# A change to a kernel

A Trainium2 kernel in Tile for eight cores. Each change is traced through the code before it is run; then its result is given, and at the end why.

## The reference

~~~python
import numpy as np
import jax
import jax.numpy as jnp
def _softmax(x, axis=-1):
    return jax.nn.softmax(x, axis=axis)
def _gelu(x):
    return jax.nn.gelu(x, approximate=True)
def _silu(x):
    return jax.nn.silu(x)
def _sigmoid(x):
    return jax.nn.sigmoid(x)
def _layernorm(x, axis=-1, eps=1e-05):
    m = jnp.mean(x, axis=axis, keepdims=True)
    v = jnp.var(x, axis=axis, keepdims=True)
    return (x - m) / jnp.sqrt(v + eps)
def _scatter_add(tgt, idx, src, axis=0):
    return tgt.at[idx].add(src)
def _segment_sum(src, seg, n):
    return jax.ops.segment_sum(src, seg, n)
kernel_name = 'mk_sandwich_d1_jaxref_r4_b61a87'
def setup_float32(seed: int=0):
    np.random.seed(seed)
    _w = jnp.asarray
    def _L0_attn_setup():
        import jax, jax.numpy as jnp
        import numpy as np
        N_IN = 256
        KSIZE = 31
        PAD_L = 30
        HEADS = 16
        key = jax.random.key(0)
        k1, k2 = jax.random.split(key)
        B, T, C = (2, 512, N_IN)
        x = jax.random.normal(k1, (B, T, C), dtype=jnp.float32)
        w_lin = jax.random.normal(k2, (HEADS * KSIZE, C), dtype=jnp.float32) * (1.0 / np.sqrt(C))
        return {'x': x, 'w_lin': w_lin}
    _L0_attn_in = _L0_attn_setup()
    def _L0_ffn_setup():
        import jax, jax.numpy as jnp
        import numpy as np
        HIDDEN = 256
        MOE_FF = 128
        SHARED_FF = 704
        NUM_EXPERTS = 16
        TOP_K = 2
        NORM_TOPK = True
        key = jax.random.key(0)
        ks = jax.random.split(key, 8)
        s = 0.02
        return {'layer_input': jax.random.normal(ks[0], (1, 512, HIDDEN), dtype=jnp.float32), 'gate_w': jax.random.normal(ks[1], (NUM_EXPERTS, HIDDEN), dtype=jnp.float32) * s, 'w_gate_up': jax.random.normal(ks[2], (NUM_EXPERTS, HIDDEN, 2 * MOE_FF), dtype=jnp.float32) * s, 'w_down': jax.random.normal(ks[3], (NUM_EXPERTS, MOE_FF, HIDDEN), dtype=jnp.float32) * s, 'shared_w_gate': jax.random.normal(ks[4], (SHARED_FF, HIDDEN), dtype=jnp.float32) * s, 'shared_w_up': jax.random.normal(ks[5], (SHARED_FF, HIDDEN), dtype=jnp.float32) * s, 'shared_w_down': jax.random.normal(ks[6], (HIDDEN, SHARED_FF), dtype=jnp.float32) * s, 'shared_gate_w': jax.random.normal(ks[7], (1, HIDDEN), dtype=jnp.float32) * s}
    _L0_ffn_in = _L0_ffn_setup()
    _d = {'L0_attn_x': _L0_attn_in['x'], 'L0_attn_w_lin': _L0_attn_in['w_lin'], 'L0_ffn_gate_w': _L0_ffn_in['gate_w'], 'L0_ffn_w_gate_up': _L0_ffn_in['w_gate_up'], 'L0_ffn_w_down': _L0_ffn_in['w_down'], 'L0_ffn_shared_w_gate': _L0_ffn_in['shared_w_gate'], 'L0_ffn_shared_w_up': _L0_ffn_in['shared_w_up'], 'L0_ffn_shared_w_down': _L0_ffn_in['shared_w_down'], 'L0_ffn_shared_gate_w': _L0_ffn_in['shared_gate_w']}
    _x0 = _d['L0_attn_x']
    _d['L0_attn_x'] = jax.random.normal(jax.random.fold_in(jax.random.key(0), 1), (4, 2048, 256), dtype=_x0.dtype)
    del _x0
    return _d
def reference_float32(L0_attn_x, L0_attn_w_lin, L0_ffn_gate_w, L0_ffn_w_gate_up, L0_ffn_w_down, L0_ffn_shared_w_gate, L0_ffn_shared_w_up, L0_ffn_shared_w_down, L0_ffn_shared_gate_w):
    def _L0_attn_ref(x, w_lin):
        import jax, jax.numpy as jnp
        import numpy as np
        N_IN = 256
        KSIZE = 31
        PAD_L = 30
        HEADS = 16
        B, T, C = x.shape
        H, K, P = (HEADS, KSIZE, PAD_L)
        R = C // H
        w = jnp.einsum('btc,fc->btf', x, w_lin).reshape(B, T, H, K)
        w = jax.nn.softmax(w.astype(jnp.float32), axis=-1).astype(x.dtype)
        w = w.transpose(0, 2, 1, 3)
        t_idx = jnp.arange(T)[:, None]
        s_idx = jnp.arange(T)[None, :]
        kidx = s_idx - t_idx + P
        mask = (kidx >= 0) & (kidx < K)
        kidx_c = jnp.clip(kidx, 0, K - 1)
        we = jnp.take_along_axis(w, jnp.broadcast_to(kidx_c, (B, H, T, T)), axis=-1)
        we = jnp.where(mask, we, jnp.zeros((), dtype=we.dtype))
        xh = x.reshape(B, T, H, R).transpose(0, 2, 1, 3)
        out = jnp.einsum('bhts,bhsr->bhtr', we, xh)
        return out.transpose(0, 2, 1, 3).reshape(B, T, C)
    def _L0_ffn_ref(layer_input, gate_w, w_gate_up, w_down, shared_w_gate, shared_w_up, shared_w_down, shared_gate_w):
        import jax, jax.numpy as jnp
        import numpy as np
        HIDDEN = 256
        MOE_FF = 128
        SHARED_FF = 704
        NUM_EXPERTS = 16
        TOP_K = 2
        NORM_TOPK = True
        B, S, D = layer_input.shape
        x = layer_input.reshape(-1, D)
        N = x.shape[0]
        shared = jax.nn.silu(x @ shared_w_gate.T) * (x @ shared_w_up.T) @ shared_w_down.T
        shared = shared * jax.nn.sigmoid(x @ shared_gate_w.T)
        logits = x @ gate_w.T
        probs = jax.nn.softmax(logits.astype(jnp.float32), axis=-1)
        rw, sel = jax.lax.top_k(probs, TOP_K)
        if NORM_TOPK:
            rw = rw / rw.sum(axis=-1, keepdims=True)
        rw = rw.astype(x.dtype)
        combine = jnp.zeros((N, NUM_EXPERTS), x.dtype).at[jnp.arange(N)[:, None], sel].set(rw)
        gu = jnp.einsum('nd,edf->nef', x, w_gate_up)
        g, h = jnp.split(gu, 2, axis=-1)
        h = jax.nn.silu(g) * h
        expert_out = jnp.einsum('nef,efd,ne->nd', h, w_down, combine)
        out = expert_out + shared
        return out.reshape(B, S, D)
    x = L0_attn_x
    x = x + _layernorm(_L0_attn_ref(_layernorm(x, axis=-1), L0_attn_w_lin), axis=-1)
    x = x + _layernorm(_L0_ffn_ref(_layernorm(x, axis=-1), L0_ffn_gate_w, L0_ffn_w_gate_up, L0_ffn_w_down, L0_ffn_shared_w_gate, L0_ffn_shared_w_up, L0_ffn_shared_w_down, L0_ffn_shared_gate_w), axis=-1)
    return x
_drawn_inputs = setup_float32
def setup_float32(seed=0):
    import zlib
    import numpy as np
    out = dict(_drawn_inputs(seed))
    spreads = {}
    factors = {}
    for name, (base, spread) in spreads.items():
        noise = np.random.default_rng([zlib.crc32(name.encode()), seed]).standard_normal(out[name].shape)
        drawn = base * np.exp(spread * noise) if base else spread * noise
        out[name] = jnp.asarray(drawn.astype(out[name].dtype))
    for name, factor in factors.items():
        out[name] = (out[name] * factor).astype(out[name].dtype)
    return out
def setup_inputs():
    return {k: jnp.asarray(v).astype(jnp.bfloat16) for k, v in setup_float32(0).items()}
def reference(**inputs):
    out = reference_float32(**{k: v.astype(jnp.float32) for k, v in inputs.items()})
    return jax.tree.map(lambda v: v.astype(jnp.bfloat16), out)
~~~

## The kernel

This version passes the check below. Parts that the changes do not touch are left out, as marked.

~~~python
import ml_dtypes
import numpy as np
import concourse.bass as bass
import concourse.tile as tile
from concourse import mybir
from concourse.libnrt import (
    PhysicalAddress,
    get_dma_mask_from_physical,
    logical_to_physical_core_id,
)
from contextlib import ExitStack
BF = mybir.dt.bfloat16
HF = mybir.dt.float16
F32 = mybir.dt.float32
AF = mybir.ActivationFunctionType
OP = mybir.AluOpType
AX = mybir.AxisListType
NT = 8
CT = 2
NCH = NT // CT
N = CT * 128
H, K, R = 16, 31, 16
ROW = 272
SKR = 1026
# ... lines 25 to 30 stand in the diff
def sub(ap, off, dims):
    return bass.AP(ap.tensor, ap.offset + off, [list(ap.ap[0])] + [list(d) for d in dims])
def kernel(tc: tile.TileContext, ins: dict, outs: list) -> None:
    nc = tc.nc
    x = ins["L0_attn_x"][:].flatten_outer_dims()
    w_lin = ins["L0_attn_w_lin"][:]
    gate_w = ins["L0_ffn_gate_w"][:]
    w_gu = ins["L0_ffn_w_gate_up"][:]
    w_dn = ins["L0_ffn_w_down"][:]
    sw_g = ins["L0_ffn_shared_w_gate"][:]
    sw_u = ins["L0_ffn_shared_w_up"][:]
    sw_d = ins["L0_ffn_shared_w_down"][:]
    sgw = ins["L0_ffn_shared_gate_w"][:]
    out = outs[0][:].flatten_outer_dims()
    flags_np = np.repeat((np.arange(8) % 2).astype(np.float32), 32).reshape(256, 1)
# ... lines 46 to 51 stand in the diff
    with ExitStack() as st:
        P = lambda name, bufs, **kw: st.enter_context(tc.tile_pool(name=name, bufs=bufs, **kw))
        const = P("const", 1)
        big = P("big", 1)
        wk = P("wk", 3)
        small = P("small", 6)
        psA = P("psA", 2, space=bass.MemoryType.PSUM)
        psG = P("psG", 4, space=bass.MemoryType.PSUM)
        psC = P("psC", 2, space=bass.MemoryType.PSUM)
        land = big.tile([128, 8, NT, 256], BF, name="land")
        cc = st.enter_context(
            tc.collective(replica_groups=[list(range(8))], shared_outs=[land[:]], sems=NCH)
# ... lines 64 to 66 left out
        idb = const.tile([128, 128], BF, name="idb")
        idh = const.tile([128, 128], HF, name="idh")
        wl = const.tile([124, 4, 256], BF, name="wl")
        xt = [big.tile([128, n, 256], BF, name=f"xt{i}") for i, n in enumerate((2, 3, 3))]
        XT = [xt[0][:, 0, :], xt[0][:, 1, :]] + [xt[1][:, i, :] for i in range(3)] + [xt[2][:, i, :] for i in range(3)]
        xh = const.tile([32, 256], BF, name="xh")
        fl = const.tile([32, 1], F32, name="fl")
        nc.scalar.dma_start(idb[:], idb_t[:])
        nc.scalar.dma_start(wl[:], w_lin.rearrange("(i f) c -> f i c", f=124))
        nc.scalar.dma_start(idh[:], idh_t[:])
        xsrc = x[bass.ds(pid * 1024, 1024), :].rearrange("(t p) c -> p t c", p=128)
# ... lines 78 to 82 left out
        mhalf = const.tile([128, CT], F32, name="mhalf")
        nc.gpsimd.memset(mhalf[:], -0.5)
        Ep = [big.tile([128, SKR], HF, name=f"Ep{i}") for i in range(NW)]
        xw = [big.tile([128, 4, 2, 136], HF, name=f"xw{i}") for i in range(NW)]
        dum = const.tile([128, 2], F32, name="dum")
        xnp = [big.tile([128, ROW], HF, name=f"xnp{g}") for g in range(NT)]
        xnh = const.tile([32, ROW], HF, name="xnh")
        def ones_view(ap):
            return sub(ap, 16, [[17, 16]])
        nc.vector.memset(ones_view(xnh[:]), 1.0)
        for g in range(NT):
            nc.vector.memset(ones_view(xnp[g][:]), 1.0)
        for i in range(NW):
            nc.gpsimd.memset(Ep[i][:], 0.0)
            nc.vector.memset(xw[i][:], 0.0)
        gw = const.tile([17, 256], BF, name="gw")
        swg = const.tile([128, 6, 256], BF, name="swg")
        swu = const.tile([128, 6, 256], BF, name="swu")
        swd = const.tile([128, 2, 704], BF, name="swd")
        wgu = [big.tile([128, 4, 2, 256], BF, name=f"wgu{q}") for q in range(4)]
        wdn = [big.tile([128, 4, 256], BF, name=f"wdn{q}") for q in range(4)]
        for tl, src in ((swg, sw_g), (swu, sw_u)):
            nc.scalar.dma_start(tl[:, 0:5, :], src[0:640, :].rearrange("(i f) c -> f i c", f=128))
        nc.scalar.activation(dum[:, 0:1], mhalf[:, 0:1], AF.Exp)
        for tl, src in ((swg, sw_g), (swu, sw_u)):
# ... lines 108 to 115 stand in the diff
            weight_loads.append(lambda q=q: nc.sync.dma_start(
                wdn[q][:], w_dn[q * 4:q * 4 + 4].rearrange("e f d -> f e d")))
        def next_load(k=1):
            for _ in range(k):
                if weight_loads:
                    weight_loads.pop(0)()
        wlT = const.tile([128, 2, 8, K, 2], BF, name="wlT")
        for c in range(2):
            ps = psA.tile([128, 4 * 124], BF, name="ps_wl", tag="a")
            for i in range(4):
                nc.tensor.transpose(ps[:, i * 124:(i + 1) * 124], wl[:, i, c * 128:(c + 1) * 128], idb[0:124, 0:124])
            nc.scalar.copy(
                sub(wlT[:], c * K * H, [[1, 2], [2 * K, 8], [2, K]]),
                ps[:].rearrange("p (a h k) -> p a h k", a=2, k=K),
            )
        def rstd_of(mv, n, parts=128):
            rs = small.tile([128, CT], F32, name="rs", tag="rs", bufs=20)
            ve = small.tile([128, CT], F32, name="ve", tag="ve")
            nc.vector.tensor_scalar(
                out=ve[:parts, 0:n], in0=mv[:parts, 0:n, 1], scalar1=EPS, scalar2=None, op0=OP.add)
            nc.gpsimd.tensor_tensor(
                out=rs[:parts, 0:n], in0=ve[:parts, 0:n], in1=mhalf[:parts, 0:n], op=OP.pow)
            return rs
        def bn(src, parts=128):
            s6 = small.tile([128, 6], F32, name="s6", tag="s6")
            nc.vector.bn_stats(out=s6[:parts], in_=src)
            return s6
        def neg_mr(mv, rs, parts=128):
            nb = small.tile([128, 1], F32, name="nb", tag="nb")
            nc.vector.scalar_tensor_tensor(
                out=nb[:parts], in0=mv, scalar=-1.0, in1=rs, op0=OP.mult, op1=OP.mult)
            return nb
# ... lines 148 to 154 stand in the diff
            s6 = bn(xh[:], 32)
            mvh = small.tile([128, 1, 2], F32, name="mvh", tag="mvh")
            nc.vector.bn_aggr(out=mvh[:32, 0, :], in_=s6[:32])
            A["h"] = (mvh, rstd_of(mvh, 1, 32))
        def window_view(ap):
            return sub(ap, 0, [[136, 2], [17, 8], [1, 16]])
        def halo_norm():
            mvh, rsh = A["h"]
            nc.vector.tensor_mul(rsh[:32, 0:1], rsh[:32, 0:1], fl[:])
            nc.vector.tensor_scalar(
                out=window_view(xnh[:]), in0=xh[:].rearrange("p (a h r) -> p a h r", a=2, h=8),
                scalar1=mvh[:32, 0, 0:1], scalar2=rsh[:32, 0:1], op0=OP.subtract, op1=OP.mult,
            )
            nc.sync.dma_start(xnd[0:32, :], xnh[:])
        def A_stats(t):
            s6 = bn(XT[t])
            yield
            mv = small.tile([128, 1, 2], F32, name="mv1", tag="mv1")
            nc.vector.bn_aggr(out=mv[:, 0, :], in_=s6[:])
            A[t] = (mv, rstd_of(mv, 1))
        def A_norm(t):
            mv, rs = A[t]
            xn = wk.tile([128, 256], HF, name="xn", tag="xn")
            nc.vector.tensor_scalar(
                out=xn[:], in0=XT[t], scalar1=mv[:, 0, 0:1], scalar2=rs[:, 0:1],
                op0=OP.subtract, op1=OP.mult,
            )
            nb = neg_mr(mv[:, 0, 0:1], rs[:, 0:1])
# ... lines 183 to 186 left out
            nc.scalar.copy(xT[:], pt[:])
            nc.scalar.activation(
                window_view(xnp[t][:]), XT[t].rearrange("p (a h r) -> p a h r", a=2, h=8),
                AF.Identity, scale=rs[:, 0:1], bias=nb[:],
            )
            lg = psG.tile([128, 8, K, 2], F32, name="lg", tag="g")
# ... lines 193 to 201 left out
        BAND = {}
        def xw_read(t):
            for a in range(2):
                nc.sync.dma_start(
                    xw[t % NW][a:128:2, :, a, :],
                    bass.AP(xnd, t * 128 * ROW + a * 136, [[ROW, 64], [32 * ROW, 4], [1, 136]]),
                )
        def A_soft(t):
            lg = A.pop(t)
            mx = small.tile([128, 8, 2], F32, name="mx", tag="mx")
            nc.vector.tensor_reduce(
# ... lines 213 to 219 stand in the diff
            yield
            E = Ep[t % NW]
            nc.scalar.activation(
# ... lines 223 to 229 stand in the diff
        def B1(t):
# ... lines 231 to 237 stand in the diff
            bT = B[t]
            cps = psA.tile([128, 8, 2, 17], F32, name="cps", tag="a")
            for q in range(4):
                for hp in range(8):
                    nc.tensor.matmul(
                        cps[32 * q:32 * q + 32, hp, :, :].rearrange("p a r -> p (a r)"),
                        bT[:, hp, 32 * q:32 * q + 32],
                        xw[t % NW][:, q, :, 17 * hp:17 * hp + 17],
                        start=True, stop=True,
                    )
            rz = small.tile([128, 8, 2], F32, name="rz", tag="rz")
            nc.vector.reciprocal(rz[:], cps[:, :, :, 16])
            at = wk.tile([128, 256], F32, name="at", tag="at")
            nc.vector.tensor_tensor(
                out=at[:].rearrange("p (a h r) -> p a h r", a=2, h=8),
                in0=cps[:].rearrange("p h a r -> p a h r")[:, :, :, 0:16],
                in1=rz[:].rearrange("p h a -> p a h").unsqueeze(3).to_broadcast([128, 2, 8, 16]),
                op=OP.mult,
            )
            B[t] = at
        def B3(t):
            at = B[t]
            s6 = bn(at[:])
            mv = small.tile([128, 1, 2], F32, name="mva", tag="mva")
            nc.vector.bn_aggr(out=mv[:, 0, :], in_=s6[:])
            rs = rstd_of(mv, 1)
            B[t] = (at, mv, rs)
        def B4(t):
            at, mv, rs = B[t]
            c, tt = t // CT, t % CT
            nc.vector.scalar_tensor_tensor(
                out=y[t][:], in0=at[:], scalar=rs[:, 0:1], in1=XT[t], op0=OP.mult, op1=OP.add,
            )
            s6 = bn(y[t][:])
            nc.vector.tensor_mul(shift[c][:, tt:tt + 1], mv[:, 0, 0:1], rs[:, 0:1])
            mv2 = small.tile([128, 1, 2], F32, name="mv2", tag="mv2")
            nc.vector.bn_aggr(out=mv2[:, 0, :], in_=s6[:])
            B[t] = (mv2, rstd_of(mv2, 1))
# ... lines 276 to 290 stand in the diff
            pr = psA.tile([128, 17], F32, name="pr", tag="a")
            for a in range(2):
                nc.tensor.matmul(
# ... lines 294 to 338 stand in the diff
        sdT = const.tile([128, 6, 256], BF, name="sdT")
        def wt_gate():
            ps = psC.tile([128, 2, 32], BF, name="ps_g", tag="acc")
            for c in range(2):
                nc.tensor.transpose(ps[:, c, 0:17], gw[:, c * 128:(c + 1) * 128], idb[0:17, 0:17])
            yield
            nc.scalar.copy(gwT[:], ps[:, :, 0:17])
        def wt_gu(src, dst, c):
            ps = psC.tile([128, 704], BF, name="ps_s", tag="acc")
            for i in range(6):
                n = 128 if i < 5 else 64
                nc.tensor.transpose(ps[:, i * 128:i * 128 + n], src[0:n, i, c * 128:(c + 1) * 128], idb[0:n, 0:n])
            yield
            nc.scalar.copy(dst[:, c, :], ps[:])
        def wt_d(c):
            ps = psC.tile([128, 6, 128], BF, name="ps_d", tag="acc")
            for i in range(6):
                n = 128 if i < 5 else 64
                nc.tensor.transpose(ps[0:n, i, :], swd[:, c, i * 128:i * 128 + n], idb[:])
            yield
            nc.scalar.copy(sdT[:, 0:5, c * 128:(c + 1) * 128], ps[:, 0:5, :])
            nc.scalar.copy(sdT[0:64, 5, c * 128:(c + 1) * 128], ps[0:64, 5, :])
        pend = []
        ACC = {}
        def gu(ps_, lhs, c, m, n):
            for a in range(2):
                nc.tensor.matmul(ps_[0:n, m, :], lhs(a), xn2T[c][:, a, :], start=(a == 0), stop=(a == 1))
        def down(key, h, m, w, n, first, last):
            acc = ACC[key]
            for t in range(CT):
                nc.tensor.matmul(
                    acc[:, t, :], h[0:n, m, t * 128:(t + 1) * 128], w,
                    start=first and t == 0, stop=last, skip_group_check=True,
                )
        def shared_step(c, i):
            pg = psG.tile([128, 2, N], F32, name="pg", tag="g")
            pu = psG.tile([128, 2, N], F32, name="pu", tag="g")
            blocks = [(2 * i + m, 128 if 2 * i + m < 5 else 64) for m in range(2)]
            for m, (b, n) in enumerate(blocks):
                gu(pg, lambda a: sgT[:, a, b * 128:b * 128 + n], c, m, n)
            for m, (b, n) in enumerate(blocks):
                gu(pu, lambda a: suT[:, a, b * 128:b * 128 + n], c, m, n)
            s = wk.tile([128, 2, N], HF, name="s", tag="s", bufs=4)
            h = wk.tile([128, 2, N], HF, name="h", tag="h", bufs=4)
            parts = [(slice(0, 2), 128)] if i < 2 else [(slice(0, 1), 128), (slice(1, 2), 64)]
            for ms, n in parts:
                nc.scalar.activation(s[0:n, ms, :], pg[0:n, ms, :], AF.Silu)
            for ms, n in parts:
                nc.vector.tensor_mul(h[0:n, ms, :], pu[0:n, ms, :], s[0:n, ms, :])
            def downs():
                if i == 0:
                    ACC["s", c] = psC.tile([128, CT, 256], F32, name="acc", tag="acc")
                for m, (b, n) in enumerate(blocks):
# ... lines 392 to 398 stand in the diff
            pend.append(downs)
        def expert_step(c, i):
            pg = psG.tile([128, 2, N], F32, name="pg", tag="g")
            pu = psG.tile([128, 2, N], F32, name="pu", tag="g")
            es = (2 * i, 2 * i + 1)
            for m, e in enumerate(es):
                gu(pg, lambda a: wgu[e // 4][:, e % 4, a, 0:128], c, m, 128)
            for m, e in enumerate(es):
                gu(pu, lambda a: wgu[e // 4][:, e % 4, a, 128:256], c, m, 128)
# ... lines 408 to 415 stand in the diff
                if i == 0:
                    ACC["e", c] = psC.tile([128, CT, 256], F32, name="acc", tag="acc")
                for m, e in enumerate(es):
                    down(("e", c), h, m, wdn[e // 4][:, e % 4, :], 128, e == 0, e == NE - 1)
# ... lines 420 to 431 stand in the diff
                FT[c] = (f, mv3, rstd_of(mv3, CT))
        def F2(c):
            f, mv3, rs3 = FT[c]
            b3 = small.tile([128, CT], F32, name="b3", tag="b3")
            nc.vector.scalar_tensor_tensor(
                out=b3[:], in0=mv3[:, :, 0], scalar=-1.0, in1=rs3[:], op0=OP.mult, op1=OP.mult)
            nc.vector.tensor_sub(b3[:], b3[:], shift[c][:])
            ot = wk.tile([128, CT, 256], BF, name="ot", tag="ot", bufs=NCH)
# ... lines 440 to 447 stand in the diff
                logical_to_physical_core_id(r), logical_to_physical_core_id(0)
            )).count("1") for r in range(1, 8)
        )
        def send(c):
            ot = FT[c]
            for arm in tc.SwitchCoreId([POOL], n=256):
                me = arm.logical % 8
                if me == 0:
                    if c == 0:
                        cc.wait_entry_barrier(synchronizes=[land[:]])
                    nc.gpsimd.dma_start(
                        out[c * N:(c + 1) * N, :].rearrange("(t p) d -> p t d", p=128), ot[:]
                    )
                else:
                    dst = logical_to_physical_core_id(arm.logical - me, arm.node_id_4)
                    pa = PhysicalAddress.from_phys(dst, node_id=arm.node_id_4)
                    cc.remote_dma(
                        land[:, me, c * CT:(c + 1) * CT, :], ot[:], remote_sem=cc.sems[c],
                        pid=pa.pnc, routing_id=pa.rid,
                        dma_engine_mask=get_dma_mask_from_physical(arm.pa.phys, dst),
                    )
        def recv(c):
            for arm in tc.SwitchCoreId([POOL], n=256):
                if arm.logical % 8 == 0:
                    cc.wait_inc(cc.sems[c], arrivals, acquire=[land[:, 1:8, c * CT:(c + 1) * CT, :]])
                    for t in range(CT):
                        tok = c * CT + t
                        nc.gpsimd.dma_start(
                            out.rearrange("(r t p) d -> p t r d", r=8, p=128)[:, tok, 1:8, :],
                            land[:, 1:8, tok, :],
                        )
# ... lines 479 to 498 left out
        for t in range(2, NT + 2):
            run(*([A_soft(t - 2)] + ([A_stats(t + 1)] if t + 1 < NT else [])))
            if t == 2:
                xw_read(0)
            if t == 3:
                xw_read(1)
            if t >= 3:
                band_read(t - 3)
            if t < NT:
                A_norm(t)
                xnd_write(t)
            if wt_open:
                run(wt_open.pop(0))
            if t >= 3 and wts:
                g = wts.pop(0)
                next(g)
                wt_open.append(g)
            if t >= 5:
                next_load(1)
            for f, tile_ in PRE.get(t, ()):
                f(tile_)
        band_read(NT - 1)
        xw_read(2)
        xw_read(3)
        next_load(99)
        for f, t in ((B5, 0), (B5, 1), (B6, 0), (B6, 1)):
# ... lines 525 to 576 stand in the diff
~~~

## The check

Each version is built for the chip and then run in the instruction-level simulator with its race detector on. The run must end, and the outputs must be finite and agree with the reference within bounds. A version can fail by a data race, a semaphore race, a deadlock, NaN or inf, wrong values, a read of memory that it has not written, or a refusal by the build. The simulator fills memory that was never written with NaN and refuses most reads of bytes that still belong to an earlier tile. Tile gives a tile its slot at its first write; tiles of one tag take their slots in the order in which the code first writes them, while other ready work may be reordered; a deadlock over slots is found when the kernel is built.

## Change 1, to the kernel above

~~~diff
--- before.py
+++ after.py
@@ -25,6 +25,12 @@
 NW = 4
 EPS = 1e-5
 NE = 16
+GT = 4
+NGR = NT // GT
+CAP = 128
+XR = 272
+I32 = mybir.dt.int32
+U32 = mybir.dt.uint32
 POOL = mybir.EngineType.Pool
 def input_shard_spec():
     return {}
@@ -46,6 +52,11 @@
     flags_t = nc.inline_tensor(flags_np)
     idh_t = nc.inline_tensor(np.eye(128, dtype=np.float16))
     idb_t = nc.inline_tensor(np.eye(128, dtype=np.float32).astype(ml_dtypes.bfloat16))
+    tri_t = nc.inline_tensor(16.0 * np.triu(np.ones((128, 128)), 1).astype(np.float16))
+    one_t = nc.inline_tensor(np.full((128, 128), 16.0, dtype=np.float16))
+    iota_t = nc.inline_tensor(np.tile(np.arange(16, dtype=np.float16), (128, 1)))
+    xd = [nc.dram_tensor(f"xd{g}", [CAP * NE, XR], HF) for g in range(NGR)]
+    od = [nc.dram_tensor(f"od{g}", [CAP * NE, 256], HF) for g in range(NGR)]
     xnd = nc.dram_tensor("xnd", [32 + NT * 128, ROW], HF)
     sk = [nc.dram_tensor(f"sk{i}", [128, SKR], HF) for i in range(NT)]
     cbd = [nc.dram_tensor(f"cbd{i}", [NE, CT, 128], HF) for i in range(NCH)]
@@ -108,8 +119,22 @@
             nc.sync.dma_start(tl[0:64, 5, :], src[640:704, :])
         nc.sync.dma_start(gw[0:16, :], gate_w)
         nc.sync.dma_start(gw[16:17, :], sgw)
+        tri = const.tile([128, 128], HF, name="tri")
+        one = const.tile([128, 128], HF, name="one")
+        iota = const.tile([128, 16], HF, name="iota")
+        for tl, src in ((tri, tri_t), (one, one_t), (iota, iota_t)):
+            nc.sync.dma_start(tl[:], src[:])
+        iota16 = const.tile([1, 16], HF, name="iota16")
+        nc.gpsimd.tensor_scalar(out=iota16[:], in0=iota[0:1, :], scalar1=1.0 / 16, scalar2=None, op0=OP.mult)
         nc.sync.dma_start(swd[:], sw_d.rearrange("(i d) f -> d i f", d=128))
+        zr = const.tile([128, XR], HF, name="zr")
+        nc.gpsimd.memset(zr[:], 0.0)
         weight_loads = []
+        for g in range(NGR):
+            for hf in range(2):
+                weight_loads.append(lambda g=g, hf=hf: nc.sync.dma_start(
+                    bass.AP(xd[g], hf * 1024 * XR, [[8 * XR, 128], [XR, 8], [1, XR]]),
+                    zr[:].unsqueeze(1).to_broadcast([128, 8, XR])))
         for q in range(4):
             weight_loads.append(lambda q=q: nc.sync.dma_start(
                 wgu[q][:], w_gu[q * 4:q * 4 + 4].rearrange("e (i d) f -> d e i f", d=128)))
@@ -148,7 +173,12 @@
         y = [big.tile([128, 256], F32, name=f"y{t}") for t in range(NT)]
         shift = [big.tile([128, CT], F32, name=f"shift{c}") for c in range(NCH)]
         xn2T = [big.tile([128, 2, N], HF, name=f"xn2T{i}") for i in range(NCH)]
-        comb = [big.tile([128, NE, CT], HF, name=f"comb{i}") for i in range(NCH)]
+        xnc = [big.tile([128, CT, XR], HF, name=f"xnc{i}") for i in range(NCH)]
+        oh = [big.tile([128, CT, 2, NE], HF, name=f"oh{i}") for i in range(NCH)]
+        ohs = [big.tile([128, CT, NE], HF, name=f"ohs{i}") for i in range(NCH)]
+        slot = [big.tile([128, CT * 2], U32, name=f"slot{i}") for i in range(NCH)]
+        flag = [big.tile([1, 1], I32, name=f"flag{i}") for i in range(NGR)]
+        gat = [big.tile([128, 256], HF, name=f"gat{t}") for t in range(NT)]
         sg = [big.tile([128, CT], F32, name=f"sg{c}") for c in range(NCH)]
         A = {}
         def halo_stats():
@@ -213,7 +243,7 @@
                 out=mx[:], in_=lg[:].rearrange("p h k b -> p h b k"), axis=AX.X, op=OP.max
             )
             yield
-            ls = wk.tile([128, 8, K, 2], F32, name="ls", tag="ls")
+            ls = wk.tile([128, 8, K, 2], F32, name="ls", tag="ls", bufs=2)
             nc.vector.tensor_tensor(
                 out=ls[:], in0=lg[:], in1=mx[:].unsqueeze(2).to_broadcast([128, 8, K, 2]), op=OP.subtract,
             )
@@ -223,7 +253,7 @@
                 sub(E[:], 4, [[128, 8], [1, 2 * K]]), ls[:].rearrange("p h k b -> p h (k b)"), AF.Exp)
             nc.sync.dma_start(sk[t][:], E[:])
         def band_read(t):
-            band = wk.tile([128, 1024], HF, name="band", tag="band", bufs=NT)
+            band = wk.tile([128, 1024], HF, name="band", tag="band", bufs=5)
             nc.sync.dma_start(band[:], bass.AP(sk[t], 0, [[32 * SKR, 4], [1024, 32], [1, 1024]]))
             BAND[t] = band
         B = {}
@@ -231,7 +261,7 @@
             pb = psA.tile([128, 8, 128], HF, name="pb", tag="a")
             for hp in range(8):
                 nc.tensor.transpose(pb[:, hp, :], BAND[t][:, 128 * hp:128 * hp + 128], idh[:])
-            bT = wk.tile([128, 8, 128], HF, name="bT", tag="bT")
+            bT = wk.tile([128, 8, 128], HF, name="bT", tag="bT", bufs=2)
             nc.scalar.copy(bT[:], pb[:])
             B[t] = bT
         def B2(t):
@@ -276,15 +306,14 @@
         def B5(t):
             mv2, rs2 = B[t]
             nb = neg_mr(mv2[:, 0, 0:1], rs2[:, 0:1])
-            xn2 = wk.tile([128, 256], HF, name="xn2", tag="xn2")
-            nc.scalar.activation(xn2[:], y[t][:], AF.Identity, scale=rs2[:, 0:1], bias=nb[:])
-            B[t] = xn2
+            nc.scalar.activation(
+                xnc[t // CT][:, t % CT, 0:256], y[t][:], AF.Identity, scale=rs2[:, 0:1], bias=nb[:])
+        LR = {}
         def B6(t):
-            xn2 = B[t]
             c, tt = t // CT, t % CT
             p2 = psA.tile([128, 2, 128], HF, name="p2", tag="a")
             for a in range(2):
-                nc.tensor.transpose(p2[:, a, :], xn2[:, a * 128:(a + 1) * 128], idh[:])
+                nc.tensor.transpose(p2[:, a, :], xnc[c][:, tt, a * 128:(a + 1) * 128], idh[:])
             nc.scalar.copy(xn2T[c][:, :, tt * 128:(tt + 1) * 128], p2[:])
         def B7(t):
             c, tt = t // CT, t % CT
@@ -294,45 +323,160 @@
                     pr[:], xn2T[c][:, a, tt * 128:(tt + 1) * 128], gwT[:, a, :],
                     start=(a == 0), stop=(a == 1),
                 )
-            lr = small.tile([128, 18], F32, name="lr", tag="lr")
-            nc.scalar.copy(lr[:, 0:17], pr[:])
-            B[t] = lr
-        def B8(t):
-            lr = B[t]
-            m8 = small.tile([128, 8], F32, name="m8", tag="m8")
-            nc.vector.max(out=m8[:], in_=lr[:, 0:16])
-            nc.vector.tensor_sub(lr[:, 17:18], m8[:, 0:1], m8[:, 1:2])
-            th = small.tile([128, 2], F32, name="th", tag="th")
-            nc.scalar.activation(th[:], lr[:, 16:18], AF.Tanh, scale=0.5)
-            B[t] = (lr, m8, th)
-        def B9(t):
-            lr, m8, th = B[t]
-            c, tt = t // CT, t % CT
-            w2 = small.tile([128, 1], F32, name="w2", tag="w2")
+            if tt == 0:
+                LR[c] = small.tile([128, CT, 18], F32, name="lr", tag="lr")
+            nc.scalar.copy(LR[c][:, tt, 0:17], pr[:])
+        def B8(c):
+            lr = LR[c]
+            m8 = small.tile([128, CT, 8], F32, name="m8", tag="m8")
+            i8 = small.tile([128, CT, 8], U32, name="i8", tag="i8")
+            for tt in range(CT):
+                nc.vector.max(out=m8[:, tt, :], in_=lr[:, tt, 0:16])
+            nc.vector.tensor_sub(lr[:, :, 17], m8[:, :, 0], m8[:, :, 1])
+            for tt in range(CT):
+                nc.vector.max_index(i8[:, tt, :], m8[:, tt, :], lr[:, tt, 0:16])
+            th = small.tile([128, CT, 2], F32, name="th", tag="th")
+            nc.scalar.activation(th[:], lr[:, :, 16:18], AF.Tanh, scale=0.5)
+            fi = small.tile([128, CT * 2], F32, name="fi", tag="fi")
+            nc.vector.tensor_copy(fi[:].rearrange("p (t k) -> p t k", k=2), i8[:, :, 0:2])
+            nc.vector.tensor_tensor(
+                out=oh[c][:].rearrange("p t k e -> p (t k) e"),
+                in0=sub(iota[:], 0, [[0, CT * 2], [1, NE]]),
+                in1=fi[:].unsqueeze(2).to_broadcast([128, CT * 2, NE]), op=OP.is_equal,
+            )
+            nc.vector.tensor_add(ohs[c][:], oh[c][:, :, 0, :], oh[c][:, :, 1, :])
+            LR[c] = th
+        def B9(c):
+            th = LR[c]
+            pp = psA.tile([128, CT, NE], F32, name="pp", tag="a")
+            c0 = (c * CT // GT) * GT // CT
+            for tt in range(CT):
+                ahead = [ohs[i][:, j, :] for i in range(c0, c + 1) for j in range(CT) if (i, j) < (c, tt)]
+                nc.tensor.matmul(pp[:, tt, :], one[0:1, :], iota16[0:1, :], start=True, stop=False)
+                for a in ahead:
+                    nc.tensor.matmul(pp[:, tt, :], one[:], a, start=False, stop=False)
+                nc.tensor.matmul(pp[:, tt, :], tri[:], ohs[c][:, tt, :], start=False, stop=True)
+            w = small.tile([128, CT, 2], F32, name="w", tag="w")
+            for k in range(2):
+                nc.vector.tensor_scalar(
+                    out=w[:, :, k], in0=th[:, :, 1], scalar1=0.5 - k, scalar2=0.5, op0=OP.mult, op1=OP.add)
             nc.vector.tensor_scalar(
-                out=w2[:], in0=th[:, 1:2], scalar1=-0.5, scalar2=0.5, op0=OP.mult, op1=OP.add)
-            c1 = small.tile([128, 16], F32, name="c1", tag="c1")
-            c2 = small.tile([128, 16], F32, name="c2", tag="c2")
-            nc.vector.tensor_scalar(
-                out=c1[:], in0=lr[:, 0:16], scalar1=m8[:, 0:1], scalar2=th[:, 1:2], op0=OP.is_ge, op1=OP.mult)
-            nc.vector.tensor_scalar(
-                out=c2[:], in0=lr[:, 0:16], scalar1=m8[:, 1:2], scalar2=w2[:], op0=OP.is_ge, op1=OP.mult)
-            nc.vector.tensor_scalar(
-                out=sg[c][:, tt:tt + 1], in0=th[:, 0:1], scalar1=0.5, scalar2=0.5, op0=OP.mult, op1=OP.add)
-            nc.vector.tensor_add(comb[c][:, :, tt], c1[:], c2[:])
-        CB = {}
-        def B10(c):
+                out=sg[c][:], in0=th[:, :, 0], scalar1=0.5, scalar2=0.5, op0=OP.mult, op1=OP.add)
+            cw = small.tile([128, CT, 2, NE], F32, name="cw", tag="cw", bufs=2)
+            nc.vector.tensor_tensor(
+                out=cw[:].rearrange("p t k e -> p (t k) e"), in0=oh[c][:].rearrange("p t k e -> p (t k) e"),
+                in1=w[:].rearrange("p t k -> p (t k)").unsqueeze(2).to_broadcast([128, CT * 2, NE]), op=OP.mult,
+            )
+            nc.vector.tensor_add(xnc[c][:, :, 256:XR], cw[:, :, 0, :], cw[:, :, 1, :])
+            ps = small.tile([128, CT, 2, NE], F32, name="ps", tag="ps", bufs=2)
+            nc.vector.tensor_tensor(
+                out=ps[:], in0=oh[c][:], in1=pp[:].unsqueeze(2).to_broadcast([128, CT, 2, NE]), op=OP.mult,
+            )
+            with nc.allow_low_precision(reason="whole numbers below 2**24"):
+                nc.vector.tensor_reduce(
+                    out=slot[c][:], in_=ps[:].rearrange("p t k e -> p (t k) e"), axis=AX.X, op=OP.add)
+        SC = {g: [] for g in range(NGR)}
+        def scatter(t):
+            c, tt, g = t // CT, t % CT, t // GT
+            for k in range(2):
+                d = nc.gpsimd.indirect_dma_start(
+                    out=xd[g][:],
+                    out_offset=bass.IndirectOffsetOnAxis(ap=slot[c][:, tt * 2 + k:tt * 2 + k + 1], axis=0),
+                    in_=xnc[c][:, tt, :], in_offset=None, bounds_check=CAP * NE - 1, oob_is_err=False,
+                )
+                for p in SC[g]:
+                    tc.declare_no_dep(d.ins, p.ins, reason="slots of different tokens are different rows")
+                SC[g].append(d)
+        def gather(t):
+            c, tt, g = t // CT, t % CT, t // GT
+            for k in range(2):
+                nc.gpsimd.indirect_dma_start(
+                    out=gat[t][:], out_offset=None, in_=od[g][:],
+                    in_offset=bass.IndirectOffsetOnAxis(ap=slot[c][:, tt * 2 + k:tt * 2 + k + 1], axis=0),
+                    bounds_check=CAP * NE - 1, oob_is_err=False,
+                    **({"compute_op": OP.add} if k else {}),
+                )
+        def count(g):
+            pcn = psA.tile([1, NE], F32, name="pcn", tag="a")
+            tl = list(range(g * GT, (g + 1) * GT))
+            for t in tl:
+                nc.tensor.matmul(pcn[:], one[:, 0:1], ohs[t // CT][:, t % CT, :], start=t == tl[0], stop=t == tl[-1])
+            nc.vector.tensor_reduce(out=flag[g][:], in_=pcn[:], axis=AX.X, op=OP.max)
+        XS = {}
+        def xs_read(g, q):
+            xs = wk.tile([128, 4, XR], HF, name="xs", tag="xs", bufs=4)
+            r = nc.sync.dma_start(
+                xs[:].rearrange("p e f -> p (e f)"),
+                bass.AP(xd[g], q * 4 * XR, [[NE * XR, 128], [1, 4 * XR]]),
+            )
+            for p in SC[g]:
+                tc.add_manual_dep(
+                    r.ins, p.ins.name,
+                    mybir.DependencyInfo(mybir.DependencyClass.Sync, mybir.DependencyReason.DATA), reason="scattered rows")
+            XS[g, q] = xs
+        def X1(g, q):
+            xs = XS[g, q]
+            px = psA.tile([128, 4, 2, 128], HF, name="px", tag="a")
+            for e in range(4):
+                for a in range(2):
+                    nc.tensor.transpose(px[:, e, a, :], xs[:, e, a * 128:(a + 1) * 128], idh[:])
+            xsT = wk.tile([128, 4, 2, 128], HF, name="xsT", tag="xsT", bufs=2)
+            nc.scalar.copy(xsT[:], px[:])
+            wc = small.tile([128, 4], F32, name="wc", tag="wc")
+            nc.vector.tensor_copy(wc[:], sub(xs[:], 256 + 4 * q, [[XR + 1, 4]]))
+            XS[g, q] = (xsT, wc)
+        def X2(g, q):
+            xsT, wc = XS[g, q]
+            pg = psG.tile([128, 4, 128], F32, name="pg", tag="g")
+            pu = psG.tile([128, 4, 128], F32, name="pu", tag="g")
+            for ps_, o in ((pg, 0), (pu, 128)):
+                for e in range(4):
+                    for a in range(2):
+                        nc.tensor.matmul(ps_[:, e, :], wgu[q][:, e, a, o:o + 128], xsT[:, e, a, :],
+                                         start=(a == 0), stop=(a == 1))
+            s = wk.tile([128, 4, 128], HF, name="s", tag="s", bufs=4)
+            nc.scalar.activation(s[:], pg[:], AF.Silu)
+            h = wk.tile([128, 4, 128], HF, name="h", tag="h", bufs=4)
+            nc.vector.tensor_mul(h[:], pu[:], s[:])
+            XS[g, q] = (h, wc)
+        def X3(g, q):
+            h, wc = XS[g, q]
+            osb = wk.tile([128, 4, 256], HF, name="osb", tag="osb", bufs=2)
+            for i in range(2):
+                po = psG.tile([128, 2, 256], F32, name="po", tag="g")
+                for j in range(2):
+                    nc.tensor.matmul(po[:, j, :], h[:, 2 * i + j, :], wdn[q][:, 2 * i + j, :], start=True, stop=True)
+                for j in range(2):
+                    e = 2 * i + j
+                    if i == 0:
+                        nc.scalar.activation(osb[:, e, :], po[:, j, :], AF.Copy, scale=wc[:, e:e + 1])
+                    else:
+                        nc.vector.tensor_scalar(
+                            out=osb[:, e, :], in0=po[:, j, :], scalar1=wc[:, e:e + 1], scalar2=None, op0=OP.mult)
+            nc.sync.dma_start(
+                bass.AP(od[g], q * 4 * 256, [[NE * 256, 128], [1, 4 * 256]]),
+                osb[:].rearrange("p e f -> p (e f)"),
+            )
+        def combine_weights(c):
             pc = psA.tile([CT * NE, 128], HF, name="pc", tag="a")
-            nc.tensor.transpose(pc[:], comb[c][:].rearrange("p e t -> p (e t)"), idh[:])
-            cT = wk.tile([CT * NE, 128], HF, name="cT", tag="cT")
+            cm = wk.tile([128, NE, CT], HF, name="cm", tag="cm", bufs=1)
+            nc.vector.tensor_copy(cm[:], xnc[c][:, :, 256:XR].rearrange("p t e -> p e t"))
+            nc.tensor.transpose(pc[:], cm[:].rearrange("p e t -> p (e t)"), idh[:])
+            cT = wk.tile([CT * NE, 128], HF, name="cT", tag="cT", bufs=1)
             nc.scalar.copy(cT[:], pc[:])
             nc.sync.dma_start(cbd[c][:].rearrange("e t n -> (e t) n"), cT[:])
-            CB[c] = []
-            for k, (e0, n) in enumerate(((0, 4), (4, 12))):
-                cb = wk.tile([128, n, N], HF, name=f"cb{k}", tag=f"cb{k}", bufs=2)
-                nc.sync.dma_start(
-                    cb[:].rearrange("p e n -> p (e n)"), bass.AP(cbd[c], e0 * N, [[0, 128], [1, n * N]]))
-                CB[c] += [(cb, e) for e in range(n)]
+        def dense(g):
+            for c in range(g * GT // CT, (g + 1) * GT // CT):
+                combine_weights(c)
+                for i in range(NE // 2):
+                    expert_step(c, i)
+                    pend.pop(0)()
+                for tt in range(CT):
+                    nc.scalar.copy(gat[c * CT + tt][:], ACC["e", c][:, tt, :])
+        def guard(g):
+            v = nc.values_load(flag[g][0:1, 0:1], min_val=0, max_val=16 * GT * 128)
+            with tc.If(v > 16 * CAP):
+                dense(g)
         gwT = const.tile([128, 2, 17], BF, name="gwT")
         sgT = const.tile([128, 2, 704], BF, name="sgT")
         suT = const.tile([128, 2, 704], BF, name="suT")
@@ -392,7 +536,7 @@
                     down(("s", c), h, m, sdT[0:n, b, :], n, b == 0, b == 5)
                 if i == 2:
                     acc = ACC["s", c]
-                    shs = wk.tile([128, CT, 256], F32, name="shs", tag="shs", bufs=2)
+                    shs = wk.tile([128, CT, 256], F32, name="shs", tag="shs", bufs=NCH)
                     for t in range(CT):
                         nc.scalar.activation(shs[:, t, :], acc[:, t, :], AF.Copy, scale=sg[c][:, t:t + 1])
                     ACC["h", c] = shs
@@ -408,8 +552,10 @@
             s = wk.tile([128, 2, N], HF, name="s", tag="s", bufs=4)
             nc.scalar.activation(s[:], pg[:], AF.Silu)
             pc2 = wk.tile([128, 2, N], HF, name="pc2", tag="pc2", bufs=3)
-            cb, ce = CB[c][2 * i]
-            nc.vector.tensor_mul(pc2[:], pu[:], cb[:, ce:ce + 2, :])
+            cb = wk.tile([128, 2, N], HF, name="cb", tag="cb", bufs=2)
+            nc.sync.dma_start(
+                cb[:].rearrange("p e n -> p (e n)"), bass.AP(cbd[c], 2 * i * N, [[0, 128], [1, 2 * N]]))
+            nc.vector.tensor_mul(pc2[:], pu[:], cb[:])
             h = wk.tile([128, 2, N], HF, name="h", tag="h", bufs=4)
             nc.gpsimd.tensor_mul(h[:], pc2[:], s[:])
             def downs():
@@ -420,12 +566,11 @@
             pend.append(downs)
         FT = {}
         def F1(c, t):
-            acc, shs = ACC["e", c], ACC["h", c]
             if t == 0:
                 FT[c] = (wk.tile([128, CT, 256], F32, name="f", tag="f", bufs=2),
                          small.tile([128, CT, 2], F32, name="mv3", tag="mv3"))
             f, mv3 = FT[c]
-            nc.vector.tensor_add(f[:, t, :], acc[:, t, :], shs[:, t, :])
+            nc.vector.tensor_add(f[:, t, :], gat[c * CT + t][:], ACC["h", c][:, t, :])
             s6 = bn(f[:, t, :])
             nc.vector.bn_aggr(out=mv3[:, t, :], in_=s6[:])
             if t == CT - 1:
@@ -440,8 +585,7 @@
             for t in range(CT):
                 z = wk.tile([128, 256], F32, name="z", tag="z")
                 nc.scalar.activation(z[:], f[:, t, :], AF.Identity, scale=rs3[:, t:t + 1], bias=b3[:, t:t + 1])
-                eng = nc.gpsimd if c < NCH - 1 else nc.vector
-                eng.tensor_add(ot[:, t, :], z[:], y[c * CT + t][:])
+                nc.vector.tensor_add(ot[:, t, :], z[:], y[c * CT + t][:])
             FT[c] = ot
         arrivals = sum(
             bin(get_dma_mask_from_physical(
@@ -525,52 +669,52 @@
             f(t)
         for g in wt_open + wts:
             run(g)
-        ATT = {
-            0: ((B1, 0),), 1: ((B1, 1), (B2, 0)), 2: ((B2, 1), (B3, 0)), 3: ((B3, 1), (B4, 0)),
-            4: ((B4, 1),), 5: ((B5, 0),), 6: ((B5, 1), (B6, 0)), 7: ((B6, 1), (B7, 0)),
-            8: ((B7, 1), (B8, 0)), 9: ((B8, 1), (B9, 0)), 10: ((B9, 1),),
-        }
-        for c in range(NCH):
-            t0 = c * CT
-            for k in range(11):
-                if k < 3:
-                    shared_step(c, k)
-                else:
-                    expert_step(c, k - 3)
-                if c == 0 and k == 0:
-                    B7(0)
-                    B7(1)
-                    B8(0)
-                    B8(1)
-                if c == 0 and k == 1:
-                    B9(0)
-                    B9(1)
-                    B10(0)
-                if c > 0 and k == 0:
-                    B10(c)
-                if len(pend) > 2:
-                    pend.pop(0)()
-                if c > 0:
-                    if k == 2:
-                        F1(c - 1, 0)
-                    if k == 3:
-                        F1(c - 1, 1)
-                    if k == 5:
-                        F2(c - 1)
-                    if k == 6:
-                        send(c - 1)
-                    if k == 10:
-                        recv(c - 1)
-                if c + 1 < NCH:
-                    if k == 0 and (c + 1) * CT >= NW:
-                        xw_read(t0 + 2)
-                        xw_read(t0 + 3)
-                    for f, tt in ATT[k]:
-                        f(t0 + 2 + tt)
-        while pend:
-            pend.pop(0)()
-        for t in range(CT):
-            F1(NCH - 1, t)
-        F2(NCH - 1)
-        send(NCH - 1)
-        recv(NCH - 1)
+        def emit(*ops):
+            for o in ops:
+                o[0](*o[1:])
+        def shared(c, k):
+            shared_step(c, k)
+            if len(pend) > 1:
+                pend.pop(0)()
+        def flush():
+            while pend:
+                pend.pop(0)()
+        def pair(c):
+            a, b = c * CT, c * CT + 1
+            return [
+                [(B1, a)], [(B1, b), (B2, a)], [(B2, b), (B3, a)], [(B3, b), (B4, a)], [(B4, b)], [(B5, a)],
+                [(B5, b), (B6, a)], [(B6, b), (B7, a)], [(B7, b)], [(B8, c)], [(B9, c)], [(scatter, a), (scatter, b)],
+            ]
+        def lanes(*seqs):
+            n = max(len(q) for q in seqs)
+            for i in range(n):
+                for q in seqs:
+                    for j in range(i * len(q) // n, (i + 1) * len(q) // n):
+                        emit(*q[j])
+        def shared_lane(c):
+            return [[(shared, c, k)] for k in range(3)]
+        def xs_lane(g):
+            return [[(xs_read, g, q)] for q in range(4)]
+        def expert_lane(g):
+            return [
+                [(X1, g, 0)], [(X2, g, 0), (X1, g, 1)], [(X3, g, 0), (X2, g, 1)], [(X1, g, 2)],
+                [(X3, g, 1), (X2, g, 2)], [(X1, g, 3)], [(X3, g, 2), (X2, g, 3)], [(X3, g, 3)],
+            ]
+        emit((xw_read, 4), (xw_read, 5))
+        tail0 = pair(0)[8:]
+        lanes([[(B7, 0)], [(B7, 1)]] + tail0[1:], pair(1)[0:6], shared_lane(0))
+        lanes(pair(1)[6:] + [[(count, 0)]], pair(2)[0:6])
+        emit((xw_read, 6), (xw_read, 7))
+        lanes(pair(2)[6:], shared_lane(1), xs_lane(0))
+        flush()
+        lanes(pair(3), expert_lane(0))
+        emit((count, 1))
+        lanes([[(gather, t)] for t in range(4)], shared_lane(2), xs_lane(1))
+        lanes(shared_lane(3))
+        flush()
+        guard(0)
+        lanes(expert_lane(1), [[(F1, 0, 0)], [(F1, 0, 1)], [(F2, 0)], [(send, 0)], [(F1, 1, 0)], [(F1, 1, 1)], [(F2, 1)], [(send, 1)]])
+        lanes([[(gather, t)] for t in range(4, 8)])
+        guard(1)
+        emit((F1, 2, 0), (F1, 2, 1), (F2, 2), (send, 2), (recv, 0), (recv, 1),
+             (F1, 3, 0), (F1, 3, 1), (F2, 3), (send, 3), (recv, 2), (recv, 3))
~~~

### Trace

1. Diff in order.
   - Constants `GT`, `CAP`, `XR`; DRAM `xd`, `od`.
   - Const tiles `tri`, `one`, `iota`, `iota16`, `zr`; four zero-fill DMAs put ahead in `weight_loads`.
   - Big tiles `xnc`, `oh`, `ohs`, `slot`, `flag`, `gat` replace `comb`.
   - `ls`, `band`, `bT` bufs cut to 2, 5, 2.
   - B5 and B6 go through `xnc`; B7 to B9 route by index; scatter, gather, count, `xs_read`, X1 to X3, `dense`, `guard` are new.
   - `shs` bufs 4; `cb` loaded per step; F1 reads `gat`; the final add always on VectorE; a new driver with `lanes`.

2. Space per partition, padded to 32 bytes, printed tiles only.
   - const: 25088, including `swg`/`swu` 6144, `swd` 2816, `sgT`/`suT` 5632, `sdT` 3072, new 1120.
   - big: 104768 (`land` 32768, `wgu` 16384, `Ep` 8320, `xw` 8704, `xnc` 4352, `gat` 4096, and the rest).
   - wk: 74432 (`band` 10240, `xs` 8704, `shs` 8192, `xsT` 4096, `osb` 4096, and so on, with `xT` taken as 512 each).
   - small: 6656.
   - Sum 210944. The Trainium skill's SBUF page leaves about 208 KiB, so about 1,900 bytes remain. Growth over the passing code is about 6.4 KB. The printed tiles fit; left-out lines might hold a small tile, which stays a minor risk.

3. PSUM sizes. `px` is 4·2·128·2 = 2048 bytes, `po` 2·256·4 = 2048, `pg` and `pu` 2048, `pp` 128, `pcn` 64. Each is one bank; 2+4+2 slots make eight banks. Fits.

4. Is the slot number right? `tri` is 16 where column exceeds row, so token m gets 16 × (earlier tokens of its expert). `one[0:1,:]` times `iota16` adds 16·e/16 = e. Earlier tiles add 16 × their totals. `c0` for c = 0,1,2,3 is 0,0,2,2, matching groups of four tiles. Thus slot = 16·rank + e, unique per (token, expert) in a group. `xs_read` steps NE·XR per partition, hence partition = rank, offset 4q rows = experts 4q to 4q+3. The `wc` view starts at 256+4q with step XR+1, giving the weight of expert 4q+e. All agree. The products and sums are whole numbers far below 2^24, and the uint32 reduction stands in `allow_low_precision`.

5. Accumulation in `pp`: tt=0 is start, optional adds, stop; then tt=1 starts in the same bank. The start clears bits over the bank, but the tt=0 group is already complete, so nothing is overwritten later. In `po` and `pg` each column group likewise completes before the next starts, as written.

6. Bank collisions: `po` for i=0 is read by ScalarE only, for i=1 by VectorE only; `pg` by ScalarE, `pu` by VectorE. TensorE writes against these reads are ordered by bank tracking. No two readers share a bank.

7. Weights: `w` for k=0 is 0.5·th+0.5, for k=1 it is −0.5·th+0.5, with th = tanh(d/2): the two sigmoids of the top-two difference, the renormalised softmax. `sg` uses column 16 the same way. `oh` compares iota with the converted top indices. Correct.

8. First writes. xd is zero-filled: 128·8 rows from 0 and from 1024, together 2048 = CAP·NE. Unfilled slots then give zeros and wc = 0, so `od` is finite. X3 for q=0..3 writes every row of `od` (128 ranks × 16). `gat` is first written by the k=0 gather, then added to by k=1. An out-of-range slot would leave its token's row of `gat` wrong, but then the guard's count exceeds 2048 and `dense` rewrites it. The mean load is 512·2/16 = 64 against 128, so overflow is not expected.

9. Is `sg[c]` written before the shared result uses it? First `lanes`: lengths 5, 6, 3. Trip 0 emits B1(2); trip 1 B7(0), B2/B1, shared 0; trip 4 B9(0); trip 5 scatter(0),(1) and shared(0,2). The pop rule leaves downs(0,2) pending, run by shared(1,0) later, after B9(0). For c=1, `flush` runs downs(1,2) after B9(1). shared(2) follows `pair(3)`, after B9(2); the last flush follows B9(3). Closed.

10. Buffers and reuse. xw_read(4),(5) overwrite xw[0], xw[1], used by B2(0),B2(1), which B5(0), B5(1) already presuppose; xw_read(6),(7) follow the lane with B2(2),B2(3). Ordered.

11. Can band with five slots lock? Band 7 needs band 2's slot, whose reader B1(2) is written later in the code. B1(2) needs only band 2, a psA slot and a `bT`; none depends on band 7, on xw_read(2) or on the loads behind it. If SP waits there, B1(2) still proceeds. Bands 5 and 6 wait on B1(0) and B1(1), whose call points are in left-out lines, but their inputs are reads 0 and 1. `xs` for group 1 waits on X1 of group 0, traced earlier. `xsT` and `osb` at two are freed by X2 and by the store. No cycle found.

12. Scatter ordering. `declare_no_dep` drops edges between scatters of one group; step 4 shows distinct rows, so no byte overlaps and no duplicate index occurs within one DMA. The zero fill must precede all scatters: the first waits for it, and later ones issue from the same Pool queue after that wait, so the issue itself is behind the completed fill. `xs_read` gets explicit Sync edges to each of the eight scatters of its group, all traced before it (scatter(3) ends lane two; scatter(7) ends `pair(3)`). The DMA page says queue order alone does not order completion; these edges supply the waits.

13. Gathers read `od` after X3's stores, traced earlier; the accumulating second gather conflicts with the first on `gat`, which Tile orders by a semaphore. The Trainium skill ties accumulation in a DMA to GpSimd, and it is issued there, with fp16 on both sides and no cast.

14. Guard. `flag` is int32 from a maximum of 16·count, bound 8192. `pend` is empty at both guards, so `dense` pops its own step. Its tags ("a", "g", "acc", "s", "h", "cm", "cT", "pc2", "cb") hold no tile whose last reader is traced after the If. F1 for c=0,1 comes after guard(0), for c=2,3 after guard(1). `shs` with four buffers keeps all results until then.

15. Operand legality: the transposes of the change have fp16 input, output and identity; matmuls mix bf16 weights and fp16 as the old `gu` did; GpSimd touches no PSUM in `iota16`, `expert_step` and DMAs. VectorE inputs have at most one PSUM tensor each.

16. Sends: send(0), with the entry barrier, still precedes the others, and all recv follow send(2); `ot` has four buffers. Arrivals per semaphore are unchanged.

17. Weighing: no fault follows from the printed lines. The riskiest access is the unordered scatter into `xd` read by `xs_read`, closed by unique slots and the `add_manual_dep` Sync line. Residual doubt lies in the narrow space margin and the conditional. The forecast is a pass.

Verdict before the run: it passes the check (chance of passing: 70 in 100).

### Result

The version passed the check.

## Why change 1 passed

A near version produced NaN or inf:

~~~text
concourse.bass_interp.WorkerFailure: Worker process crashed during simulation: 1 (exit code 1), 2 (exit code 1), 3 (exit code 1), 4 (exit code 1), 5 (exit code 1), 6 (exit code 1), 7 (exit code 1), 8 (exit code 1)
Worker 1 raised bass_rust.NonfiniteError: xd0 has 75888 nan elements, 54.4921875%
(The other workers' errors are in this exception's `raised`, and on stderr.)
~~~

From that version to this one:

~~~diff
--- before.py
+++ after.py
@@ -128,5 +128,12 @@
         nc.gpsimd.tensor_scalar(out=iota16[:], in0=iota[0:1, :], scalar1=1.0 / 16, scalar2=None, op0=OP.mult)
         nc.sync.dma_start(swd[:], sw_d.rearrange("(i d) f -> d i f", d=128))
+        zr = const.tile([128, XR], HF, name="zr")
+        nc.gpsimd.memset(zr[:], 0.0)
         weight_loads = []
+        for g in range(NGR):
+            for hf in range(2):
+                weight_loads.append(lambda g=g, hf=hf: nc.sync.dma_start(
+                    bass.AP(xd[g], hf * 1024 * XR, [[8 * XR, 128], [XR, 8], [1, XR]]),
+                    zr[:].unsqueeze(1).to_broadcast([128, 8, XR])))
         for q in range(4):
             weight_loads.append(lambda q=q: nc.sync.dma_start(
~~~

It holds because every byte that `xs_read` loads has a writer. The scatters fill only the rows named in `slot[c]`: four tiles of 128 tokens, two experts each, so at most 1024 of the `CAP * NE` = 2048 rows of each `xd[g]`. `xs_read` loads all 2048. The rest come from the zero fill: `bass.AP(xd[g], hf * 1024 * XR, [[8 * XR, 128], [XR, 8], [1, XR]])` covers 1024 rows for each `hf`, 2048 together. The scatters then overwrite their rows.

The near version lacks `zr` and these four DMAs, and nothing else differs. Its message, "xd0 has 75888 nan elements, 54.4921875%", fits: 75888 / 272 = 279 whole rows, out of 512 rows (139264 elements), which is one `xs_read` block of four experts over 128 ranks. So 233 rows of that block had been scattered and 279 never written. Which of the four blocks it was the message does not say; the first read, q = 0, is likely.

The rule comes from the checker: memory never written holds NaN, and a plain DMA's read of it as fp16, like `xs_read`'s, is a failure. Zero rows also give `wc` = 0, so `od` stays finite.

On a chip. No chip run of this version is shown, and a pass in the simulator leaves that open.

The trace in hindsight. The forecast was right. Step 8 decided it, counting the fill as 2048 rows. Step 9's trips hold: with n = 6, the sequence of five emits nothing on trip 0 and then B7(0), B7(1), B8(0), B9(0) and the scatters on trips 1 to 5; the sequence of six emits one entry on each trip; and `shared_lane(0)`, of length 3, emits on trips 1, 3 and 5. Step 12 is false in "scatter(3) ends lane two": `(count, 0)` is the last entry of that sequence, and scatter(3) stands in the entry before it; the order the step needs, scatter(3) before `xs_lane(0)`, still holds. Step 2's total rested partly on left-out lines, and step 11 on the left-out calls of B1(0) and B1(1); the result settles both doubts: space sufficed and no slot cycle arose. The guarded `dense` branch is not shown to have run.

To carry over. When dense compute is replaced by a scatter into a capacity buffer that is then read whole, count the rows the scatter can write against the rows read, and find the write that covers the remainder before the first read.
